# A change to a kernel

A Trainium2 kernel in raw Bass. Each change is traced through the code before it is run; then its result is given, and at the end why.

## The inputs

From the reference program:

~~~python
kernel_name = 'mk_conv_attn_hybrid_d2_conv_nchw96_f8f633'
~~~

The reference program's inputs, by name, type and shape:

~~~text
x: float32 [8, 96, 64, 64]
L0_conv_ln1_g: float32 [96]
L0_conv_ln1_b: float32 [96]
L0_conv_skip_scale: float32 [96]
L0_conv_ln2_g: float32 [96]
L0_conv_ln2_b: float32 [96]
L0_conv_skip_scale2: float32 [96]
L0_conv_in_proj_w: float32 [384, 96]
L0_conv_conv2d_w: float32 [192, 1, 3, 3]
L0_conv_conv2d_b: float32 [192]
L0_conv_x_proj_w: float32 [4, 38, 192]
L0_conv_dt_projs_w: float32 [4, 192, 6]
L0_conv_dt_projs_b: float32 [4, 192]
L0_conv_A_logs: float32 [768, 16]
L0_conv_Ds: float32 [768]
L0_conv_out_norm_g: float32 [192]
L0_conv_out_norm_b: float32 [192]
L0_conv_out_proj_w: float32 [96, 192]
L0_conv_cab_w1: float32 [32, 96, 3, 3]
L0_conv_cab_b1: float32 [32]
L0_conv_cab_w2: float32 [96, 32, 3, 3]
L0_conv_cab_b2: float32 [96]
L0_conv_ca_w1: float32 [3, 96, 1, 1]
L0_conv_ca_b1: float32 [3]
L0_conv_ca_w2: float32 [96, 3, 1, 1]
L0_conv_ca_b2: float32 [96]
L1_attn_Wqkv: float32 [96, 288]
L1_attn_bqkv: float32 [288]
L1_attn_Wff: float32 [96, 96]
L1_attn_bff: float32 [96]
L1_ffn_W1: float32 [384, 96]
L1_ffn_b1: float32 [384]
L1_ffn_W2: float32 [96, 384]
L1_ffn_b2: float32 [96]
~~~

## The kernel

This version passes the check below. Parts that the changes do not touch are left out, as marked.

~~~python
import concourse.bass as bass
import numpy as np
from concourse import mybir
from contextlib import ExitStack
F32 = mybir.dt.float32
BF16 = mybir.dt.bfloat16
F16 = mybir.dt.float16
F8 = mybir.dt.float8e5
ALU = mybir.AluOpType
ACT = mybir.ActivationFunctionType
AX_X = mybir.AxisListType.X
NB, C, H, W = 8, 96, 64, 64
L = H * W
DI = 2 * C
DA = 128
DR = DI - DA
NS = 16
RANK = 6
XR3 = 3 * (RANK + 2 * NS)
NDIR = 4
# ... lines 21 to 23 left out
GROUPS = 32
# ... lines 25 to 30 left out
CH = 512
NCH = L // CH
# ... lines 33 to 47 left out
POOLED = (2, 5, 7, 10, 13, 15)
NP = len(POOLED)
PRE_AT = 2
DT_AT = (7, 9, 11)
Y_AT = 5
LN_AT = 9
LN_EXP_SET = 6
def column_map():
    at, cols = 0, {}
    for name, shape in (
        ("conv_b", (2,)), ("conv_wr", (9,)), ("dt_b", (6,)), ("ln1", (2,)), ("on", (2, 2)),
# ... lines 59 to 61 left out
        ("ident", (128,)), ("ones_c", (C,)), ("ones_di", (128,)), ("block3", (C,)), ("groups", (GROUPS,)),
        ("minus_ab", (2,)), ("heads", (C,)), ("shifts", (C,)), ("eps", (1,)), ("one", (1,)),
# ... lines 64 to 68 left out
    at, cols = 0, {}
# ... lines 70 to 74 left out
    at, cols = 0, {}
# ... lines 76 to 79 left out
def build(nc, x, weights, phase_weights, setup_weights, out, gate_dram, gn_dram):
# ... lines 81 to 86 left out
    def put(name, shape, dt):
        size = int(np.prod(shape[1:])) * (4 if dt == F32 else 2 if dt in (BF16, F16) else 1)
        t = nc.alloc_sbuf_tensor_at(name, shape, dt, offset=place[0])
        place[0] += (size + 31) // 32 * 32
        return t
# ... lines 92 to 97 left out
    d_sum = put("d_sum", [128, 2], F32)
# ... lines 99 to 101 left out
    b2_q8 = put("b2_q8", [C, 1], F8)
    b1_q = put("b1_q", [128, MT], F32)
# ... lines 104 to 109 stand in the diff
    KB16 = L * 4
    B0 = 6 * KB16
    PADB = (PAD * PAD * 4 + 31) // 32 * 32
    B1, B2, C0 = B0 + PADB, B0 + 2 * PADB, B0 + 3 * PADB
    def big(name, slot, parts=128):
        return at(name, [parts, L], F32, slot)
    def col(name, p=128, i=None):
        first, shape = cols[name]
        ap = wt[0:p, first:first + int(np.prod(shape))]
        if len(shape) == 2:
            ap = ap.rearrange("p (a b) -> p a b", a=shape[0])
        if len(shape) == 3:
            ap = ap.rearrange("p (a b c) -> p a b c", a=shape[0], b=shape[1])
        return ap if i is None else ap[:, i:i + 1]
# ... lines 124 to 132 left out
    def scol(t, name, p=128):
        first, shape = scols[name]
        ap = t[0:p, first:first + int(np.prod(shape))]
        return ap.rearrange("p (a b) -> p a b", a=shape[0]) if len(shape) == 2 else ap
    x_tok = at("x_tok", [128, GROUPS, C], F32, B2 + 1536)
    x_nat = big("x_nat", C0 + 512, C)
# ... lines 139 to 142 left out
    rs1 = big("rs1", 5 * KB16, C)
    pad_a = at("pad_a", [128, PAD, PAD], F32, B0)
# ... lines 145 to 151 stand in the diff
    ur = big("ur", KB16)
    parts = at("parts", [XR3, NDIR, L], BF16, 2 * KB16)
# ... lines 154 to 156 left out
    ur_rows = at("ur_rows", [128, L // 2], F32, 2 * KB16 + HALF)
# ... lines 158 to 200 left out
    x3 = big("x3", 2 * KB16, C)
# ... lines 202 to 205 left out
    y16 = at("y16", [C, 2, CH], F16, B0 + 15 * KB1)
    y16b = at("y16b", [C, 2, CH], F16, B0 + 17 * KB1)
    q1 = at("q1", [C, 2, CH], F8, B0 + 19 * KB1)
    setup = at("setup", [128, n_scols], F32, 0)
    dt_r = at("dt_r", [XR3, 8, 128], F32, KB16)
    w_x3_sb = at("w_x3_sb", [128, post_col - x3_col], F32, 2 * KB16)
    w_x3_up = at("w_x3_up", [128, post_col - x3_col], F32, 3 * KB16)
    with ExitStack() as ctx:
        ps2 = [ctx.enter_context(nc.psum_tensor(f"ps{i}", [128, SC], F32)) for i in range(4)]
        ps = [[t[:, s * CH:(s + 1) * CH] for s in range(SLOTS)] for t in ps2]
        names = """w_loaded w_in_loaded post_w_loaded setup_act setup_dve setup_pool setup_d
        x_nat_in x_tok_in gn_stats gn_dve mean_mm gn_mm gn_act scales_ready x_turned gn_scaled gn_ready
        ln1_mean_mm ln1_centered ln1_squared ln1_var_mm ln1_log ln1_rsqrt ln1_unit ln1_ready pads_zero
        xi_mm xi_out mix_mm xr_out za_mm za_out zr_out halo_mm gn_stored gates_ready gates_stored
        conv_mm conv_taps u_ready conv_r conv_p conv_sum ur_ready ur_in xp_mm xp_hi xp_out xp_rest xp_mid xp_low
        parts_zero bc_stored parts_in
# ... lines 222 to 226 left out
        cpad_zero side_zero ln2_ready hs_zero cab1_mm sides_out side_mm gelu_out cab2_mm cb_out pooled ca1_mm ca1_out ca2_mm ca_ready
        x_back x1_skipped x2_ready
        t1_mean_mm t1_centered t1_squared t1_var_mm t1_log t1_rsqrt tn_ready tn_one kv_mm kv_copied kvt_mm
        kvt_out m_mm m_out f_mm f_out attn_mm x3_ready
        t2_mean_mm t2_centered t2_squared t2_var_mm t2_log t2_rsqrt q1_ready h_mm h_half h_biased h_quant
        y_mm y_half y_biased y_ready stored""".split()
        S = {n: ctx.enter_context(nc.semaphore(n)) for n in names}
        xv = x.rearrange("b c h w -> b c (h w)")
        xt = x.rearrange("b c h w -> b (c h w)").rearrange("b (g p c) -> (b g) p c", p=128, c=C)
        ov = out.rearrange("b c h w -> b c (h w)")
        def load_x(sp, b, nat_in, tok_in):
            sp.dma_start(x_nat[:, :], xv[bass.ds(b, 1)].rearrange("a c l -> (a c) l")).then_inc(nat_in, 16)
# ... lines 239 to 244 stand in the diff
                sp.dma_start(wt[:, :], weights).then_inc(S["w_loaded"], 16)
                sp.dma_start(setup[:, :], setup_weights).then_inc(S["w_loaded"], 16)
                sp.dma_start(w_x3_sb[:, :], phase_weights[:, x3_col:post_col]).then_inc(S["w_loaded"], 16)
                sp.dma_start(w_x3_up[DR:128, :], phase_weights[0:DR, x3_col:post_col]).then_inc(S["w_loaded"], 16)
                load_x(sp, 0, S["w_loaded"], S["w_loaded"])
                sp.wait_ge(S["w_loaded"], 80 + 16 * GROUPS)
# ... lines 251 to 260 stand in the diff
                                          scol(setup, "sel", XR3)[:, half, :].unsqueeze(2).broadcast_to([XR3, NS, 128]))
                src = scol(setup, "dt_w", XR3)
                nc.vector.tensor_copy(dt_w[:, 0, :, :], src).then_inc(S["setup_dve"], 1)
                dve.wait_ge(S["setup_dve"], 1)
                nc.vector.tensor_tensor(dt_r[:, :, :], src, dt_w[:, 0, :, :], ALU.subtract).then_inc(S["setup_dve"], 1)
                dve.wait_ge(S["setup_dve"], 2)
                nc.vector.tensor_copy(dt_w[:, 1, :, :], dt_r[:, :, :]).then_inc(S["setup_dve"], 1)
                dve.wait_ge(S["setup_dve"], 3)
                nc.vector.tensor_tensor(dt_w[:, 2, :, :], dt_r[:, :, :], dt_w[:, 1, :, :], ALU.subtract)
                nc.vector.tensor_reduce(d_sum[:, :], scol(setup, "ds"), AX_X, ALU.add).then_inc(S["setup_d"], 1)
                dve.wait_ge(S["setup_d"], 1)
                for i in range(2):
                    nc.vector.tensor_scalar(d_diag[:, i, :], col("ident"), d_sum[:, i:i + 1], None, ALU.mult)
                nc.vector.tensor_copy(w1_q[:, :], scol(setup, "w1_t", C), saturate=False)
                nc.vector.tensor_copy(w2_q[:, :, :], scol(setup, "w2_t"), saturate=False)
                nc.vector.tensor_copy(b1_q8[:, :], col("b1"), saturate=False).then_inc(S["setup_dve"], 1)
                nc.vector.tensor_copy(b2_q8[:, :], col("b2", C), saturate=False).then_inc(S["setup_dve"], 1)
                dve.wait_ge(S["setup_dve"], 5)
                nc.vector.tensor_copy(b1_q[:, :], b1_q8[:, :])
                nc.vector.tensor_copy(b2_q[:, :], b2_q8[:, :])
                dve.wait_ge(S["setup_act"], 1)
                nc.vector.tensor_scalar(a_neg[:, :, :], a_neg[:, :, :], -1.0, None, ALU.mult)
                dve.wait_ge(S["setup_pool"], 1)
                w3, w3_up = phase_col(w_x3_sb, "w_x3"), phase_col(w_x3_up, "w_x3")
                for g in range(2):
                    for order in range(2):
                        places = ((w3, order, order, 0, 128), (w3, 2 + order, 2, DR * order, DR * order + DR))
                        for from_, i, src, lo_p, hi_p in places + (((w3_up, 4, 2, DR, 128),) if order == 0 else ()):
                            for to, st, first, count in ((NS * g, 2 * g, 3 * NS * order, NS),
                                                         (C_ROW + NS * g, 2 * g + 1, 3 * NS * order, NS),
# ... lines 291 to 302 stand in the diff
            return slice(j * RPC + by, j * RPC + by + RPC) if isinstance(j, int) else bass.ds(j * RPC + by, RPC)
        def rc(ap):
            return ap.rearrange("p (r w) -> p r w", w=W)
        def staggered(*stages):
            for t in range(NCH + max(lag for lag, _ in stages)):
# ... lines 308 to 317 left out
        def ln_center(dve, j, src, bank, mean_mm, cen, centered):
            dve.wait_ge(mean_mm, j + 1)
            dve.tensor_tensor(cen[:, sl(j)], src[0:C, sl(j)], bank[0:C, :], ALU.subtract).then_inc(centered, 1)
# ... lines 321 to 323 left out
        def ln_root(act, j, bank, var_mm, root, logged, done, p=C):
            act.wait_ge(var_mm, j + 1)
            act.activation(root[:, sl(j)], bank[0:p, :], ACT.Ln, bias=col("eps", p)).then_inc(logged, 1)
            act.wait_ge(logged, j + 1)
            act.activation(root[:, sl(j)], root[:, sl(j)], ACT.Exp, scale=-0.5).then_inc(done, 1)
        def ln_unit(dve, j, cen, root, rooted, unit, done):
            dve.wait_ge(rooted, j + 1)
            dve.tensor_tensor(unit[0:C, sl(j)], cen[:, sl(j)], root[:, sl(j)], ALU.mult).then_inc(done, 1)
        def prep_a(img):
            bank = dict(zip(("turn0", "turn1", "mean", "za", "var", "halo", "xi", "mix"), sum(ps, [])))
            with nc.Block() as block:
                @block.sync
                def _(sp):
                    for to, from_, count in ((0, 0, 128 + DR), (128 + DR, 384, DR), (128 + 2 * DR, 128, DR),
                                             (128 + 3 * DR, 256, 128)):
                        sp.dma_start(w_in_sb[:, to:to + count], phase_weights[:, from_:from_ + count])\
                          .then_inc(S["w_in_loaded"], 16)
                    sp.wait_ge(S["gn_ready"], NCH)
                    sp.dma_start(gn_dram, gn_t[:, :]).then_inc(S["gn_stored"], 16)
                @block.gpsimd
                def _(pool):
                    pool.memset(pad_a[:, :, :], 0.0).then_inc(S["pads_zero"], 1)
                    pool.memset(pad_r[:, :, :], 0.0).then_inc(S["pads_zero"], 1)
                    for t in range(PE_TAPS):
                        pool.tensor_tensor(conv_diag[:, t, :], col("ident"), conv_w[:, t:t + 1].broadcast_to([128, 128]),
                                           ALU.mult)
# ... lines 350 to 361 stand in the diff
                                       scale=col("ln1", C, 0)).then_inc(S["ln1_ready"], 1)
                    def z_out(j):
                        act.wait_ge(S["za_mm"], j + 1)
                        act.copy(gate_a[:, sl(j)], bank["za"]).then_inc(S["za_out"], 1)
                        act.wait_ge(S["mix_mm"], j + 1)
                        p = slice(DR, 128) if j < NCH // 2 else slice(0, DR)
                        act.copy(gate_r[p, sl(j % (NCH // 2))], bank["mix"][p, :]).then_inc(S["zr_out"], 1)
                    staggered((1, lambda j: ln_square(act, j, cen1, S["ln1_centered"], sq1, S["ln1_squared"])),
                              (2, lambda j: ln_root(act, j, bank["var"], S["ln1_var_mm"], rs1, S["ln1_log"],
                                                    S["ln1_rsqrt"])),
# ... lines 372 to 400 stand in the diff
                        dve.tensor_tensor(four(gn_t[:, sl(j)]), four(gn_t[:, sl(j)]), shift, ALU.add)\
                           .then_inc(S["gn_ready"], 1)
                    def x_out(j):
# ... lines 404 to 406 left out
                        dve.tensor_copy(pad_a[:, rows(j, 1), 1:W + 1], rc(bank["xi"])).then_inc(S["xi_out"], 1)
                        dve.wait_ge(S["mix_mm"], j + 1)
                        p = slice(0, DR) if j < NCH // 2 else slice(DR, 128)
                        dve.tensor_copy(pad_r[p, rows(j % (NCH // 2), 1), 1:W + 1], rc(bank["mix"][p, :]))\
# ... lines 411 to 415 left out
                    staggered((0, normalise),
                              (1, lambda j: ln_center(dve, j, gn_t, bank["mean"], S["ln1_mean_mm"], cen1,
                                                      S["ln1_centered"])),
                              (3, lambda j: ln_unit(dve, j, cen1, rs1, S["ln1_rsqrt"], cen1, S["ln1_unit"])),
# ... lines 420 to 434 stand in the diff
                        for q in range(4):
                            mm = pe.transpose(bank[f"turn{j % 2}"][0:C, q * 128:(q + 1) * 128], x_tok[:, 4 * j + q, :],
# ... lines 437 to 442 stand in the diff
                        pe.matmul(bank["xi"], w_in[:, 0:128], cen1[:, sl(j)], start=True, stop=True)\
                          .then_inc(S["xi_mm"], 1)
                        wait_free(pe, S["xr_out"], j)
                        wait_free(pe, S["zr_out"], j)
                        pe.matmul(bank["mix"], low if j < NCH // 2 else up, cen1[:, sl(j)], start=True, stop=True)\
# ... lines 448 to 467 left out
        def to_rows(eng, o, part, g, kind):
# ... lines 469 to 471 left out
            return eng.dma_start(bc_dram[2 * g + kind, 1, :, part * (L // 2):(part + 1) * (L // 2)],
                                 xf_col[part][row:row + NS, :])
        def prep_b():
            xp_bank = [ps[2 + i // SLOTS][i % SLOTS] for i in range(2 * SLOTS)]
            conv_ring = (ps2[0], ps2[1], ps2[3])
            def conv_bank(i):
                return conv_ring[i % len(conv_ring)]
# ... lines 479 to 484 stand in the diff
                    sp.dma_start(gate_dram[DA:DI, L // 2:L], gate_r[0:DR, :]).then_inc(S["gates_stored"], 16)
                    sp.wait_ge(S["ur_ready"], 2)
                    half_of = ur[DR:128, :].rearrange("p (w h) -> p w h", h=H)
                    sp.dma_start(half_of[:, :, 0:HH], ur_cols[0:DR, :, :]).then_inc(S["ur_in"], 16)
                    sp.dma_start(half_of[:, :, HH:H], ur_cols[DR:128, :, :]).then_inc(S["ur_in"], 16)
                    sp.dma_start(ur[0:DR, 0:L // 2], ur_rows[0:DR, :]).then_inc(S["ur_in"], 16)
                    sp.dma_start(ur[0:DR, L // 2:L], ur_rows[DR:128, :]).then_inc(S["ur_in"], 16)
                    sp.wait_ge(S["xp_hi"], NCH)
                    for g in range(2):
                        to_parts(sp, 0, 0, g, hi).then_inc(S["parts_in"], 16)
                        to_parts_dt(sp, 0, 0, g, hi).then_inc(S["parts_in"], 16)
                    sp.wait_ge(S["xp_out"], NCH)
                    for g in range(2):
                        for kind in range(2):
                            to_rows(sp, 0, 0, g, kind).then_inc(S["bc_stored"], 16)
                    sp.wait_ge(S["xp_mid"], NCH)
                    for g in range(2):
                        to_parts(sp, 0, 1, g, mid).then_inc(S["parts_in"], 16)
                        to_parts_dt(sp, 0, 1, g, mid).then_inc(S["parts_in"], 16)
                    sp.wait_ge(S["xp_low"], NCH)
                    for g in range(2):
                        to_parts(sp, 0, 2, g, low).then_inc(S["parts_in"], 16)
                        to_parts_dt(sp, 0, 2, g, low).then_inc(S["parts_in"], 16)
                    sp.wait_ge(S["xp_out"], NCH + NCH // 2)
                    for g in range(2):
                        for kind in range(2):
                            to_rows(sp, 1, 0, g, kind).then_inc(S["bc_stored"], 16)
                    sp.wait_ge(S["gates_stored"], 48)
                    sp.wait_ge(S["bc_stored"], 8 * 16)
                    sp.wait_ge(S["parts_in"], 12 * 16)
                @block.gpsimd
                def _(pool):
                    def tap_times(t):
                        tap = pad_r[:, t // 3:t // 3 + POOL_ROWS, t % 3:t % 3 + W]
                        pool.tensor_scalar(rc(conv_tap[:, t % 2, :] if t else conv_acc[:, :]), tap,
                                           col("conv_wr")[:, t:t + 1], None, ALU.mult).then_inc(S["conv_p"], 1)
                    tap_times(0)
                    tap_times(1)
                    for t in range(1, 9):
                        if t > 1:
                            pool.wait_ge(S["conv_sum"], t - 1)
                        if t < 8:
                            tap_times(t + 1)
                        pool.wait_ge(S["conv_p"], t + 1)
                        pool.tensor_tensor(conv_acc[:, :], conv_acc[:, :], conv_tap[:, t % 2, :], ALU.add)\
                            .then_inc(S["conv_sum"], 1)
                    pool.wait_ge(S["ur_in"], 64)
                    pool.wait_ge(S["xp_mm"], NCH)
                    for k in (1, 3):
                        pool.memset(parts[0:6 * NS, k, :], 0.0).then_inc(S["parts_zero"], 1)
                @block.tensor
                def _(pe):
# ... lines 537 to 577 left out
                def _(act):
                    def u_out(i):
                        act.wait_ge(S["conv_taps"], (9 - PE_TAPS) * (i + 1))
                        act.activation(ua[:, i * SC:(i + 1) * SC], conv_bank(i)[:, :], ACT.Silu,
                                       bias=col("conv_b", 128, 0)).then_inc(S["u_ready"], 1)
# ... lines 583 to 587 left out
                    def ur_out(src, first, count):
                        bias = col("conv_b", 128, 1)
# ... lines 590 to 624 left out
                def _(dve):
                    def r_tap(t):
# ... lines 627 to 629 left out
                        if t == 0:
                            dve.tensor_scalar(acc, tap, weight, None, ALU.mult).then_inc(S["conv_r"], 1)
# ... lines 632 to 653 left out
                    def remainder(i):
# ... lines 655 to 659 left out
                        dve.tensor_tensor(rest[:, i % SLOTS, :], xp_bank[i % (2 * SLOTS)][0:PIECE, :],
                                          hi[o][:, sl(j)], ALU.subtract).then_inc(S["xp_rest"], 1)
# ... lines 662 to 671 left out
        def scan():
# ... lines 673 to 697 left out
            with nc.Block() as block:
                @block.sync
                def _(sp):
                    def spread_row(T, at, kind, n, dst, landed):
                        if T % 3 < 2:
                            sp.dma_start(dst, bc_dram[2 * (T // 3) + kind, T % 3, n:n + 1, span(at * SC, SC)]
                                         .broadcast_to([128, SC])).then_inc(S[landed], 16)
                        else:
                            for h in range(2):
                                sp.dma_start(dst[DR * h:DR * h + DR, :],
                                             bc_dram[2 * (T // 3) + kind, h, n:n + 1, span(at * SC, SC)]
                                             .broadcast_to([DR, SC])).then_inc(S[landed], 16)
# ... lines 710 to 739 left out
                def _(pe):
                    pe.sem_inc(S["summed"], CREDIT)
# ... lines 742 to 805 left out
                def _(act):
# ... lines 807 to 819 left out
                    def softplus_abs(T, g):
                        bias = col("dt_b", 128, T)
# ... lines 822 to 840 left out
                    def steps(T, c, previous, following):
                        g = c + T * NSC
                        for n in range(NS):
# ... lines 844 to 846 left out
                            act.activation(pb[n % 2][:, :] if n in POOLED else decay[:, n % 2, :], delta[:, :], ACT.Exp,
                                           scale=a_neg[:, T, n:n + 1]).then_inc(S["decayed"], 1)
# ... lines 849 to 877 left out
                def _(dve):
                    dve.sem_inc(S["scanned"], CREDIT)
# ... lines 880 to 885 left out
                    def softplus_high(g):
                        dve.wait_ge(S["dt_low"], g + 1)
                        dve.tensor_tensor(pc[:, :], relu_v[:, :], pc[:, :], ALU.subtract).then_inc(S["dt_high"], 1)
                    def softplus_sum(g):
                        dve.wait_ge(S["dt_high"], g + 1)
                        dve.wait_ge(S["dt_ln"], g + 1)
                        dve.tensor_tensor(pc[:, :], zexp[:, :], pc[:, :], ALU.add).then_inc(S["delta_sum"], 1)
# ... lines 893 to 935 left out
                    dve.tensor_tensor(du[:, :], pc[:, :], u_of(0, 0), ALU.mult).then_inc(S["du_ready"], 1)
                    each_chunk(steps)
                @block.gpsimd
                def _(pool):
                    pool.sem_inc(S["weighted"], CREDIT)
                    pool.sem_inc(S["dbu_pooled"], CREDIT)
                    def times_b(T, c, i):
                        g = c + T * NSC
                        pool.wait_ge(S["du_ready"], g + 1)
                        pool.wait_ge(S[f"b_in_{i % BRING}"], b_landed(T, c, i))
                        last = POOLED[i - BRING] if i >= BRING else POOLED[i - BRING] - NS
                        pool.wait_ge(S["scanned"], g * NS + last + 1 + CREDIT)
                        pool.tensor_tensor(dbu[:, i % BRING, :], b_sb[:, i % BRING, :], du[:, :], ALU.mult)\
                            .then_inc(S["dbu_pooled"], 1)
                    def steps(T, c, previous, following):
                        g = c + T * NSC
                        for n in range(NS):
                            if n + 2 in POOLED:
                                times_b(T, c, POOLED.index(n + 2))
                            pool.wait_ge(S["carried"], g * NS + n + 1 + CREDIT)
                            pool.wait_ge(S[f"c_in_{n % CRING}"], c_landed(T, c, n))
                            pool.tensor_tensor(state[:, slot(g, n), :], state[:, slot(g, n), :], c_sb[:, n % CRING, :],
                                               ALU.mult).then_inc(S["weighted"], 1)
                    each_chunk(steps)
        def post_a(img):
            bank = dict(zip(("yr", "on_mean", "on_var", "out", "ln2_mean", "ln2_var", "cab1_0", "cab1_1"),
                            sum(ps, [])))
            with nc.Block() as block:
                @block.sync
                def _(sp):
                    sp.dma_start(gate_a2[:, :], gate_dram[0:DA, :]).then_inc(S["back_in"], 16)
                    sp.dma_start(gate_r2[:, :], gate_dram[DA:DI, :]).then_inc(S["back_in"], 16)
                    sp.dma_start(gn_2[:, :], gn_dram).then_inc(S["back_in"], 16)
                    sp.dma_start(post_w[:, :], phase_weights[:, post_col:n_pcols]).then_inc(S["post_w_loaded"], 16)
                    sp.wait_ge(S["x1_ready"], NCH)
                    sp.dma_start(x_nat2[:, :], img(xv)).then_inc(S["x_back"], 16)
                @block.tensor
                def _(pe):
# ... lines 974 to 1002 left out
                    pe.wait_ge(S["post_w_loaded"], 16)
# ... lines 1004 to 1032 left out
                def _(act):
# ... lines 1034 to 1041 left out
                    def on_affine(j):
                        act.wait_ge(S["on_unit"], j + 1)
                        act.activation(ya[:, sl(j)], ya[:, sl(j)], ACT.Identity, bias=col("on")[:, 0, 1:2],
                                       scale=col("on")[:, 0, 0:1])
                        act.activation(yrc[:, sl(j)], yrc[:, sl(j)], ACT.Identity, bias=col("on", DR)[:, 1, 1:2],
                                       scale=col("on", DR)[:, 1, 0:1]).then_inc(S["on_affine"], 1)
                    def ln2_affine(j):
                        act.wait_ge(S["ln2_unit"], j + 1)
                        act.activation(cpad[:, rows(j, 1), :], rc(cen2[:, sl(j)]), ACT.Identity,
                                       bias=col("ln2", C, 1), scale=col("ln2", C, 0)).then_inc(S["ln2_ready"], 1)
# ... lines 1052 to 1069 left out
                    def cab2_out(j):
                        act.wait_ge(S["cab2_mm"], j + 1)
                        act.activation(cb[:, sl(j)], ps[0][j % 2][0:C, :], ACT.Identity,
                                       bias=col("cab2_b", C)).then_inc(S["cb_out"], 1)
                    staggered((1, gelu), (3, cab2_out))
                    act.wait_ge(S["ca1_mm"], 1)
                    act.activation(small[0:SQ3, 17:18], ps[1][0][0:SQ3, 0:1], ACT.Relu, bias=col("ca1_b", SQ3),
                                   scale=1.0 / L).then_inc(S["ca1_out"], 1)
                    act.wait_ge(S["ca2_mm"], 1)
                    act.activation(small[0:C, 18:19], ps[1][1][0:C, 0:1], ACT.Sigmoid,
                                   bias=col("ca2_b", C)).then_inc(S["ca_ready"], 1)
                @block.gpsimd
                def _(pool):
                    pool.wait_ge(S["gated"], NCH)
                    pool.memset(cpad[:, 0:1, :], 0.0).then_inc(S["cpad_zero"], 1)
                    pool.memset(cpad[:, H + 1:H + 2, :], 0.0).then_inc(S["cpad_zero"], 1)
                    pool.memset(hs[:, :, :], 0.0).then_inc(S["hs_zero"], 1)
                @block.vector
                def _(dve):
# ... lines 1089 to 1105 left out
                    def skip(j):
                        dve.wait_ge(S["out_mm"], j + 1)
                        dve.scalar_tensor_tensor(x1[:, sl(j)], gn_2[:, sl(j)], col("skip", C), bank["out"][0:C, :],
                                                 ALU.mult, ALU.add).then_inc(S["x1_ready"], 1)
# ... lines 1110 to 1114 left out
                    with dve.Fori(0, NCH) as j:
                        dve.scalar_tensor_tensor(x1[:, sl(j)], x1[:, sl(j)], col("skip2", C), x_nat2[:, sl(j)],
                                                 ALU.mult, ALU.add).then_inc(S["x1_skipped"], 1)
# ... lines 1118 to 1135 left out
                    dve.tensor_reduce(small[0:C, 16:17], small[0:C, 20:20 + NCH], AX_X, ALU.add)\
                       .then_inc(S["pooled"], 1)
        def post_b(img, b):
            bank = dict(zip(("t1_mean", "t1_var", "kv0", "kv1", "kvt", "m", "f"), sum(ps, [])))
            bank.update(zip(("attn", "t2_mean", "t2_var", "y", "h0", "h1", "h2"), sum(ps, [])))
            with nc.Block() as block:
                @block.sync
                def _(sp):
                    load_x(sp, sp.snap((b + 1) % NB), S["x_nat_in"], S["x_tok_in"])
                    with sp.Fori(0, 4) as i:
# ... lines 1146 to 1157 stand in the diff
                            for q in range(2):
                                t = 2 * i + q
# ... lines 1160 to 1163 left out
                    def kv_sum(j):
                        pe.wait_ge(S["kv_copied"], 2 * j + 2)
                        for t in range(4 * j, 4 * j + 4):
                            mm = pe.matmul(bank["kvt"][0:C, 0:C], kv[:, t, C:2 * C], kv[:, t, 0:C],
# ... lines 1168 to 1185 stand in the diff
                        pe.matmul(bank["attn"][0:C, :], f_sb[:, :], tn[:, sl(j)], start=True, stop=True)\
                          .then_inc(S["attn_mm"], 1)
# ... lines 1188 to 1193 left out
                    def back(j):
                        pe.wait_ge(S["h_quant"], j + 1)
                        wait_free(pe, S["y_half"], j)
# ... lines 1197 to 1199 left out
                        mm.then_inc(S["y_mm"], 1)
# ... lines 1201 to 1207 left out
                def _(act):
# ... lines 1209 to 1215 left out
                    staggered((0, lambda j: ln_square(act, j, cen3, S["t1_centered"], sq3, S["t1_squared"])),
                              (1, lambda j: ln_root(act, j, bank["t1_var"], S["t1_var_mm"], rs3, S["t1_log"],
                                                    S["t1_rsqrt"])),
# ... lines 1219 to 1224 stand in the diff
                        for m in range(MT):
                            act.wait_ge(S["h_mm"], j * MT + m + 1)
                            act.copy(h16[:, j % 2, m, :], bank[f"h{m}"]).then_inc(S["h_half"], 1)
                    def quantise(j):
                        act.wait_ge(S["h_biased"], j + 1)
                        if j >= 2:
                            act.wait_ge(S["y_mm"], j - 1)
                        act.activation(h8[:, j % 2, :, :], h16b[:, j % 2, :, :], ACT.Copy, saturate=False)\
                           .then_inc(S["h_quant"], 1)
                    def y_half(j):
                        act.wait_ge(S["y_mm"], j + 1)
                        if j >= 2:
                            act.wait_ge(S["y_biased"], j - 1)
                        act.copy(y16[:, j % 2, :], bank["y"][0:C, :]).then_inc(S["y_half"], 1)
# ... lines 1239 to 1243 left out
                def _(pool):
                    pool.memset(tn[C:C + 1, :], 1.0).then_inc(S["tn_one"], 1)
                @block.vector
                def _(dve):
                    def weigh(j):
# ... lines 1249 to 1251 left out
                        dve.scalar_tensor_tensor(x1[:, sl(j)], cb[:, sl(j)], small[0:C, 18:19], x1[:, sl(j)],
                                                 ALU.mult, ALU.add).then_inc(S["x2_ready"], 1)
                    staggered((0, weigh),
# ... lines 1255 to 1266 stand in the diff
                           .then_inc(S["x3_ready"], 1)
                    def quantised_input(j):
# ... lines 1269 to 1271 left out
                        dve.tensor_tensor(q1[:, j % 2, :], cen3[:, sl(j)], rs3[:, sl(j)], ALU.mult,
# ... lines 1273 to 1281 left out
                    def finish(j):
                        dve.wait_ge(S["y_half"], j + 1)
                        dve.tensor_scalar(y16b[:, j % 2, :], y16[:, j % 2, :], b2_q[:, 0:1], None, ALU.add)\
                           .then_inc(S["y_biased"], 1)
                        dve.wait_ge(S["y_biased"], j + 1)
                        dve.tensor_tensor(x3[:, sl(j)], x3[:, sl(j)], y16b[:, j % 2, :], ALU.add)\
                           .then_inc(S["y_ready"], 1)
# ... lines 1289 to 1292 left out
        with nc.Fori(0, NB) as b:
            def img(ap):
                return ap[bass.ds(b, 1)].rearrange("a c l -> (a c) l")
            prep_a(img)
            prep_b()
            scan()
            post_a(img)
            post_b(img, b)
            with nc.Block() as block:
# ... lines 1302 to 1308 stand in the diff
    scols, sn = setup_columns()
    pcols, pn = phase_columns()
# ... lines 1311 to 1313 left out
    def put(name, value, p0=0):
        t, (first, shape) = (wt, cols[name]) if name in cols else (wp, pcols[name]) if name in pcols else \
            (ws, scols[name])
        value = _np.asarray(value)
        t[p0:p0 + value.shape[0], first:first + int(_np.prod(shape))] = value.reshape(value.shape[0], -1)
# ... lines 1319 to 1330 left out
    ds = g["Ds"].reshape(NDIR, DI)
# ... lines 1332 to 1357 left out
    on = _np.zeros((128, 2, 2), _np.float32)
# ... lines 1359 to 1391 left out
    part = _np.where(row < 6 * NS, row // NS % 3, (row - 6 * NS) // RANK)
# ... lines 1393 to 1416 left out
~~~

## The check

Each version is built for the chip and then run in the instruction-level simulator with its race detector on. The run must end, and the outputs must be finite and agree with the reference within bounds. A version can fail by a data race, a semaphore race, a deadlock, NaN or inf, wrong values, a read of memory that it has not written, or a refusal by the build. The simulator fills memory that was never written with NaN and refuses most reads of bytes that still belong to an earlier tile. The race detector takes semaphore waits and drains, with what follows from them, as order. Queue order serves between TensorE's matmuls and transposes, except in the row-tile case below; on another engine it does not order a compute instruction's write after an earlier compute instruction's read, whatever the distance. It also counts as data races, when nothing orders them, two engines on one PSUM bank and 32-partition quadrant, reads included; two matmuls from different row tiles of one tiling mode into one bank and quadrant; and two Pool instructions in which different Q7 cores both read or both write the same 16 partitions, the cores being counted from each operand's start partition. A wait on an engine's compute instruction covers its earlier compute instructions. Most reads of SBUF or PSUM bytes last written under another tensor's name are refused, padding included.

## Change 1, to the kernel above

~~~diff
--- before.py
+++ after.py
@@ -104,6 +104,8 @@
     b2_q = put("b2_q", [C, 1], F32)
     carry = put("carry", [128, NS], F32)
     w_xp = put("w_xp", [128, 5, 128], F32)
+    gn_scale = put("gn_scale", [C, GROUPS], F32)
+    gn_shift = put("gn_shift", [C, GROUPS], F32)
     base = place[0]
     def at(name, shape, dt, offset):
         return nc.alloc_sbuf_tensor_at(name, shape, dt, offset=base + offset)
@@ -145,7 +147,7 @@
     pad_r = at("pad_r", [128, HH + 2, PAD], F32, B1)
     gate_a = big("gate_a", B2)
     gate_r = at("gate_r", [128, L // 2], F32, 4 * KB16)
-    gn_small = at("gn_small", [C, 64], F32, C0)
+    gn_work = at("gn_work", [C, 352], F32, B2 + 14336)
     conv_diag = at("conv_diag", [128, PE_TAPS, 128], F32, C0 + 512 + 20480)
     rest = at("rest", [PIECE, SLOTS, CH], F32, C0 + 512)
     ua = big("ua", 0)
@@ -239,6 +241,44 @@
             with sp.Fori(0, GROUPS) as g:
                 sp.dma_start(x_tok[:, bass.ds(g, 1), :].rearrange("p a c -> p (a c)"),
                              xt[bass.ds(b * GROUPS + g, 1)].rearrange("a p c -> (a p) c")).then_inc(tok_in, 16)
+        def ln_exp_tables(act):
+            act.add_instruction(mybir.InstLoadActFuncSet(name=nc.get_next_instruction_name(),
+                                                         act_func_set_id=LN_EXP_SET, ins=[], outs=[]))
+        gn_bank = ps[3][1]
+        def group_stats(dve):
+            for j in range(NCH):
+                dve.bn_stats(gn_work[:, 8 * j:8 * j + 6], x_nat[:, j * CH:(j + 1) * CH]).then_inc(S["gn_stats"], 1)
+            dve.wait_ge(S["gn_stats"], NCH)
+            stats = gn_work[:, 0:64].rearrange("p (j s) -> p j s", s=8)[:, :, 0:6]
+            dve.bn_aggr(gn_work[:, 64:66], stats).then_inc(S["gn_dve"], 1)
+        def group_mean(pe):
+            pe.wait_ge(S["gn_dve"], 1)
+            pe.matmul(gn_bank[0:C, 0:1], col("block3", C), gn_work[:, 64:65], start=True, stop=True)\
+              .then_inc(S["mean_mm"], 1)
+        def group_second(dve):
+            dve.wait_ge(S["mean_mm"], 1)
+            dve.tensor_tensor(gn_work[:, 66:67], gn_work[:, 64:65], gn_bank[0:C, 0:1], ALU.subtract)\
+               .then_inc(S["gn_dve"], 1)
+            dve.wait_ge(S["gn_dve"], 2)
+            dve.scalar_tensor_tensor(gn_work[:, 67:68], gn_work[:, 66:67], gn_work[:, 66:67], gn_work[:, 65:66],
+                                     ALU.mult, ALU.add).then_inc(S["gn_dve"], 1)
+            dve.wait_ge(S["gn_dve"], 3)
+            dve.tensor_copy(gn_work[:, 128:224], gn_work[:, 64:65].broadcast_to([C, C])).then_inc(S["gn_dve"], 1)
+            dve.tensor_copy(gn_work[:, 256:352], gn_work[:, 67:68].broadcast_to([C, C])).then_inc(S["gn_dve"], 1)
+        def group_rows(pe):
+            pe.wait_ge(S["gn_dve"], 5)
+            pe.matmul(gn_bank[0:C, 32:64], gn_work[:, 128:224], col("groups", C), start=True, stop=True)
+            pe.matmul(gn_bank[0:C, 64:96], gn_work[:, 256:352], col("groups", C), start=True, stop=True)\
+              .then_inc(S["gn_mm"], 1)
+        def group_root(act):
+            act.wait_ge(S["gn_mm"], 1)
+            act.activation(gn_scale[:, :], gn_bank[0:C, 64:96], ACT.Ln, bias=col("eps", C)).then_inc(S["gn_act"], 1)
+            act.wait_ge(S["gn_act"], 1)
+            act.activation(gn_scale[:, :], gn_scale[:, :], ACT.Exp, scale=-0.5).then_inc(S["gn_act"], 1)
+        def group_shift(dve):
+            dve.wait_ge(S["gn_act"], 2)
+            dve.scalar_tensor_tensor(gn_shift[:, :], gn_bank[0:C, 32:64], -1.0, gn_scale[:, :], ALU.mult, ALU.mult)\
+               .then_inc(S["scales_ready"], 1)
         with nc.Block() as block:
             @block.sync
             def _(sp):
@@ -251,10 +291,15 @@
             @block.scalar
             def _(act):
                 act.wait_ge(S["w_loaded"], 80 + 16 * GROUPS)
+                ln_exp_tables(act)
+                group_root(act)
                 nc.scalar.activation(a_neg[:, :, :], scol(setup, "a_log"), ACT.Exp).then_inc(S["setup_act"], 1)
             @block.vector
             def _(dve):
                 dve.wait_ge(S["w_loaded"], 80 + 16 * GROUPS)
+                group_stats(dve)
+                group_second(dve)
+                group_shift(dve)
                 nc.vector.tensor_copy(conv_w[:, :], scol(setup, "conv_w"))
                 for half in range(2):
                     nc.vector.tensor_copy(sel[:, :, half * 128:half * 128 + 128],
@@ -291,12 +336,20 @@
                                                          (DT0 + RANK * g, 2 * g + order, 6 * NS, RANK)):
                                 nc.vector.tensor_copy(w_xp[lo_p:hi_p, i, to:to + count],
                                                       from_[lo_p:hi_p, st, src, first:first + count])
+            @block.tensor
+            def _(pe):
+                pe.wait_ge(S["w_loaded"], 80 + 16 * GROUPS)
+                group_mean(pe)
+                group_rows(pe)
             @block.gpsimd
             def _(pool):
                 pool.memset(w_xp[:, :, :], 0.0).then_inc(S["setup_pool"], 1)
-        def ln_exp_tables(act):
-            act.add_instruction(mybir.InstLoadActFuncSet(name=nc.get_next_instruction_name(),
-                                                         act_func_set_id=LN_EXP_SET, ins=[], outs=[]))
+        with nc.Block() as block:
+            @block.sync
+            def _(sp):
+                for n in ("gn_stats", "gn_dve", "mean_mm", "gn_mm", "gn_act", "scales_ready"):
+                    sp.sem_clear(S[n])
+                sp.sem_inc(S["stored"], 64)
         def sl(j):
             return slice(j * CH, (j + 1) * CH) if isinstance(j, int) else bass.ds(j * CH, CH)
         def rows(j, by=0):
@@ -350,12 +403,6 @@
                 @block.scalar
                 def _(act):
                     ln_exp_tables(act)
-                    act.wait_ge(S["gn_mm"], 1)
-                    act.activation(gn_small[:, 0:32], bank["mix"][0:C, 32:64], ACT.Ln,
-                                   bias=col("eps", C)).then_inc(S["gn_act"], 1)
-                    act.wait_ge(S["gn_act"], 1)
-                    act.activation(gn_small[:, 0:32], gn_small[:, 0:32], ACT.Exp, scale=-0.5)\
-                       .then_inc(S["gn_act"], 1)
                     def affine(j):
                         act.wait_ge(S["ln1_unit"], j + 1)
                         act.activation(cen1[:, sl(j)], cen1[:, sl(j)], ACT.Identity, bias=col("ln1", C, 1),
@@ -372,29 +419,12 @@
                               (3, affine), (4, z_out))
                 @block.vector
                 def _(dve):
-                    for j in range(NCH):
-                        dve.bn_stats(rs1[:, 8 * j:8 * j + 6], x_nat[:, sl(j)]).then_inc(S["gn_stats"], 1)
-                    dve.wait_ge(S["gn_stats"], NCH)
-                    stats = rs1[:, 0:64].rearrange("p (j s) -> p j s", s=8)[:, :, 0:6]
-                    dve.bn_aggr(rs1[:, 64:66], stats).then_inc(S["gn_dve"], 1)
-                    dve.wait_ge(S["mean_mm"], 1)
-                    dve.tensor_tensor(rs1[:, 66:67], rs1[:, 64:65], bank["xi"][0:C, 0:1], ALU.subtract)\
-                       .then_inc(S["gn_dve"], 1)
-                    dve.wait_ge(S["gn_dve"], 2)
-                    dve.scalar_tensor_tensor(rs1[:, 67:68], rs1[:, 66:67], rs1[:, 66:67], rs1[:, 65:66],
-                                             ALU.mult, ALU.add).then_inc(S["gn_dve"], 1)
-                    dve.wait_ge(S["gn_dve"], 3)
-                    dve.tensor_copy(rs1[:, 128:224], rs1[:, 64:65].broadcast_to([C, C])).then_inc(S["gn_dve"], 1)
-                    dve.tensor_copy(rs1[:, 256:352], rs1[:, 67:68].broadcast_to([C, C])).then_inc(S["gn_dve"], 1)
-                    dve.wait_ge(S["gn_act"], 2)
-                    dve.scalar_tensor_tensor(gn_small[:, 32:64], bank["mix"][0:C, 0:32], -1.0, gn_small[:, 0:32],
-                                             ALU.mult, ALU.mult).then_inc(S["scales_ready"], 1)
-                    dve.wait_ge(S["scales_ready"], 1)
                     def normalise(j):
                         four = lambda ap: ap.rearrange("p (g t) -> p g t", g=4)
-                        scale = gn_small[:, 4 * j:4 * j + 4].unsqueeze(2).broadcast_to([C, 4, 128])
-                        shift = gn_small[:, 32 + 4 * j:36 + 4 * j].unsqueeze(2).broadcast_to([C, 4, 128])
+                        scale = gn_scale[:, 4 * j:4 * j + 4].unsqueeze(2).broadcast_to([C, 4, 128])
+                        shift = gn_shift[:, 4 * j:4 * j + 4].unsqueeze(2).broadcast_to([C, 4, 128])
                         dve.wait_ge(S["x_turned"], j + 1)
+                        dve.wait_ge(S["stored"], 16 * (j // 2 + 1))
                         dve.tensor_tensor(four(gn_t[:, sl(j)]), four(bank[f"turn{j % 2}"][0:C, :]), scale, ALU.mult)\
                            .then_inc(S["gn_scaled"], 1)
                         dve.wait_ge(S["gn_scaled"], j + 1)
@@ -420,15 +450,6 @@
                               (4, x_out))
                 @block.tensor
                 def _(pe):
-                    pe.wait_ge(S["gn_dve"], 1)
-                    pe.matmul(bank["xi"][0:C, 0:1], col("block3", C), rs1[:, 64:65], start=True, stop=True)\
-                      .then_inc(S["mean_mm"], 1)
-                    pe.wait_ge(S["gn_dve"], 5)
-                    pe.matmul(bank["mix"][0:C, 0:32], rs1[:, 128:224], col("groups", C), start=True, stop=True)
-                    pe.matmul(bank["mix"][0:C, 32:64], rs1[:, 256:352], col("groups", C), start=True, stop=True)\
-                      .then_inc(S["gn_mm"], 1)
-                    pe.wait_ge(S["scales_ready"], 1)
-                    pe.wait_ge(S["w_in_loaded"], 64)
                     w_in = w_in_sb[0:C, :]
                     def turn(j):
                         wait_free(pe, S["gn_scaled"], j, 2)
@@ -437,6 +458,8 @@
                                               col("ident"))
                         mm.then_inc(S["x_turned"], 1)
                     def in_proj(j):
+                        if j == 0:
+                            pe.wait_ge(S["w_in_loaded"], 64)
                         pe.wait_ge(S["ln1_ready"], j + 1)
                         low, up = w_in[:, 128:256], w_in[:, 128 + DR:256 + DR]
                         wait_free(pe, S["xi_out"], j)
@@ -479,6 +502,7 @@
             with nc.Block() as block:
                 @block.sync
                 def _(sp):
+                    sp.sem_clear(S["stored"])
                     sp.wait_ge(S["gates_ready"], NCH)
                     sp.dma_start(gate_dram[0:DA, :], gate_a[:, :]).then_inc(S["gates_stored"], 16)
                     sp.dma_start(gate_dram[DA:DI, 0:L // 2], gate_r[DR:128, :]).then_inc(S["gates_stored"], 16)
@@ -1146,12 +1170,13 @@
                         sp.wait_ge(S["y_ready"], (i + 1) * 2)
                         sp.dma_start(img(ov)[:, bass.ds(i * 2 * CH, 2 * CH)], x3[:, bass.ds(i * 2 * CH, 2 * CH)])\
                           .then_inc(S["stored"], 16)
-                    sp.wait_ge(S["stored"], 64)
                     sp.wait_ge(S["x_nat_in"], 16)
                     sp.wait_ge(S["x_tok_in"], 16 * GROUPS)
                 @block.tensor
                 def _(pe):
                     def kv_proj(j):
+                        if j == 0:
+                            pe.wait_ge(S["tn_one"], 1)
                         pe.wait_ge(S["tn_ready"], j + 1)
                         for i in (2 * j, 2 * j + 1):
                             wait_free(pe, S["kv_copied"], i, 2)
@@ -1168,18 +1193,19 @@
                                            start=(t == 0), stop=(t == GROUPS - 1))
                         if j == NCH - 1:
                             mm.then_inc(S["kvt_mm"], 1)
-                    pe.wait_ge(S["tn_one"], 1)
                     staggered((0, lambda j: ln_sum(pe, j, x2, S["x2_ready"], bank["t1_mean"], S["t1_centered"],
                                                    S["t1_mean_mm"])),
                               (1, lambda j: ln_sum(pe, j, sq3, S["t1_squared"], bank["t1_var"], S["t1_log"],
                                                    S["t1_var_mm"])),
                               (3, kv_proj), (4, kv_sum))
+                    group_mean(pe)
                     pe.wait_ge(S["kvt_out"], 1)
                     pe.matmul(bank["m"][0:C, 0:C], kv_m[:, :], col("w_ff", C), start=True, stop=True)\
                       .then_inc(S["m_mm"], 1)
                     pe.wait_ge(S["m_out"], 1)
                     pe.matmul(bank["f"][0:C + 1, 0:C], col("wq_t", C), m_sb[:, :], start=True, stop=True)\
                       .then_inc(S["f_mm"], 1)
+                    group_rows(pe)
                     pe.wait_ge(S["f_out"], 1)
                     def attend(j):
                         wait_free(pe, S["x3_ready"], j)
@@ -1219,6 +1245,7 @@
                               (3, kv_copy))
                     act.wait_ge(S["m_mm"], 1)
                     act.copy(m_sb[:, :], bank["m"][0:C, 0:C]).then_inc(S["m_out"], 1)
+                    group_root(act)
                     def half(j):
                         if j >= 2:
                             act.wait_ge(S["h_biased"], j - 1)
@@ -1255,12 +1282,16 @@
                               (0, lambda j: ln_center(dve, j, x2, bank["t1_mean"], S["t1_mean_mm"], cen3,
                                                       S["t1_centered"])),
                               (2, lambda j: ln_unit(dve, j, cen3, rs3, S["t1_rsqrt"], tn, S["tn_ready"])))
+                    dve.wait_ge(S["x_nat_in"], 16)
+                    group_stats(dve)
                     dve.wait_ge(S["kvt_mm"], 1)
                     dve.tensor_tensor(kv_m[:, :], bank["kvt"][0:C, 0:C], col("heads", C), ALU.mult)\
                        .then_inc(S["kvt_out"], 1)
+                    group_second(dve)
                     dve.wait_ge(S["f_mm"], 1)
                     dve.tensor_tensor(f_sb[:, :], bank["f"][0:C + 1, 0:C], col("bff_row", C + 1), ALU.add)\
                        .then_inc(S["f_out"], 1)
+                    group_shift(dve)
                     def attended(j):
                         dve.wait_ge(S["attn_mm"], j + 1)
                         dve.tensor_tensor(x3[:, sl(j)], x2[:, sl(j)], bank["attn"][0:C, :], ALU.add)\
@@ -1302,7 +1333,12 @@
                 @block.sync
                 def _(sp):
                     for n in names:
-                        sp.sem_clear(S[n])
+                        if n != "stored":
+                            sp.sem_clear(S[n])
+        with nc.Block() as block:
+            @block.sync
+            def _(sp):
+                sp.wait_ge(S["stored"], 64)
 def pack(inputs):
     import numpy as _np
     cols, n = column_map()
~~~

### Trace

1. Hunks in order.
 - Adds persistent `gn_scale` and `gn_shift`, [96,32] F32, 128 B each.
 - Replaces `gn_small` by `gn_work`, [96,352] F32 at `B2 + 14336`.
 - Adds `group_stats/mean/second/rows/root/shift` on `gn_bank = ps[3][1]`, and moves `ln_exp_tables` up.
 - Setup runs the chain for image 0. A new block clears six semaphores and adds 64 to `stored`.
 - prep_a loses the chain on ACT, DVE and PE. `normalise` gains a wait on `stored`. The `w_in_loaded` wait moves into `in_proj(0)`.
 - prep_b clears `stored`.
 - post_b drops the SP wait for `stored`, moves the `tn_one` wait, and interleaves the chain.
 - The final clear skips `stored`, and a wait for 64 follows the loop.

2. Does `gn_work` hit its neighbours? `x_tok` starts at B2+1536 and holds 32*96*4 = 12288 B, so it ends at B2+13824. `gn_work` takes 1408 B, B2+14336 to B2+15744. PAD = 66 gives PADB = 17424 rounded to 17440, so `x_nat` starts at B2+17440+512 = B2+17952. Both are clear. `gate_a` covers this range but is written in prep_a and read out in prep_b. `y16`, `y16b` and `q1` end at B0+20480, while B2 is B0+34880. Placements of kv, tn, m_sb and others are left out, so an unseen overlap cannot be excluded.

3. Is each byte of `gn_work` written under its name before a read? `bn_stats` writes 8j..8j+5 for j = 0, 3, 7, that is up to column 61. The view reads 0:6 of each eight, so gaps 6 and 7 are never read. `bn_aggr` writes 64:66; 66, 67, 128:224 and 256:352 are written before their readers. `gn_scale` is filled by Ln and rewritten by Exp, `gn_shift` by `group_shift`. All reads have writers.

4. Count `gn_dve`: aggregate 1, subtract 2, square 3, copies 4 and 5. PE waits 1, writes `gn_bank[0:C,0:1]` and raises `mean_mm`. DVE waits `mean_mm`, which also carries the aggregate's completion. It then waits 2 and 3 before each dependent op. PE waits 5 before `group_rows`, so DVE's read of column 0 is finished. ACT reads 64:96 after `gn_mm`; DVE reads 32:64 only after `gn_act` 2, after ACT's bank read. No two engines meet in the bank within the chain.

5. Is bank ps[3][1] free in post_b? `sum(ps, [])` has eight entries. The first dict names seven, t1_mean to f; the second also names seven, attn to h2. The eighth, ps[3][1], has no user. In prep_a it is "mix", in a later block. In `group_rows` both matmuls have start=True. The PSUM page of the Trainium skill says that clears bits over the bank, not data, and neither group accumulates afterwards. The results stay.

6. Operand rules: `group_shift` has one PSUM tensor, an immediate and one SBUF tensor; `group_second` has one PSUM input. All SBUF operands start at partition 0. The PSUM writes are fp32 matmuls. Legal.

7. Deadlock in setup? DVE: stats, wait `mean_mm`; PE gives it after `gn_dve` 1. PE waits 5; DVE supplies it with no other wait on another engine. ACT waits `gn_mm`, then raises `gn_act` twice; DVE goes on. ACT then raises `setup_act`, awaited later by DVE. The chain runs.

8. Deadlock in post_b? PE finishes `kv_sum`, then waits `gn_dve` 1. DVE reaches the aggregate after its staggered loop and `x_nat_in` 16, whose DMA SP issues first in the block. PE then waits `kvt_out`, given by DVE after `kvt_mm`, already issued. `m_mm`, `m_out` and `f_mm` follow. DVE's `group_second` needs only `mean_mm`. PE's `group_rows` waits 5, which DVE gives before waiting `f_mm`. ACT's `group_root` waits `gn_mm`, and `group_shift` waits `gn_act` 2. No cycle.

9. Does `x_nat` hold the next image when post_b reads it? `x_nat_in` has one DMA of 16 in the block, so 16 is the total. The old code kept `x_nat` alive to prep_a, so its bytes already had to survive post_b.

10. Removed waits. `scales_ready` no longer guards `normalise`; the consumer is now in a later block, after DVE itself wrote the shift. `w_in_loaded` 64 comes before `in_proj(0)`, the first printed `w_in` use; the transposes read `x_tok` and `ident`. `tn_one` precedes the first kv matmul on the same PE queue, and the earlier `ln_sum` calls take x2 and sq3.

11. Clears. Setup leaves gn_stats 8, gn_dve 5, and so on; the separate block clears them before post_b reuses them. Each later image clears them at its end. In prep_a nothing now waits on them.

12. `stored`: image 0 starts at 64, so waits 16 for j=0, 48 for j=4 and 64 for j=7 pass. prep_b clears it after prep_a's DVE waited 64. post_b adds 4*16. The end clear omits it. Image 1 waits 16, 16, 32, 32, 48, 48, 64, 64. The last image ends with the wait for 64 after the loop. Counts agree.

13. What may be overwritten while the stores still read `x3` at 2*KB16? Chunk j of `gn_t` is gated by store j//2, which covers chunks 2i and 2i+1, so the gate suits a `gn_t` placed on x3. The definitions of gn_t, cen1 and w_in_sb are left out. The pads are at B0 and B1, `gate_r` at 4*KB16 and `rs1` at 5*KB16, all elsewhere.

14. Can `stored` >= 16 be met by other increments? The four stores go out on SP as `y_ready` reaches 2, 4, 6, 8, with no wait between them. The DMA page of the Trainium skill says completion is not FIFO and that a shared semaphore can reach 16 before the first DMA is done. On silicon this is a true weakness at 16, 32 and 48. Whether the race detector counts single-queue DMA increments as unordered is not shown. All four come from one issuer and one queue in a fixed order, so no second engine feeds the wait. This stays open and is the largest risk.

15. Tables: `ln_exp_tables` precedes `group_root` in setup. In post_b `ln_root` used Ln and Exp just before, with only `copy` printed between; the skill calls copy a filler present in every set. Values equal the former computation.

16. Weighing: buffers, banks, counts and waits close where printed. The riskiest access is `normalise` writing `gn_t` over bytes that the image stores still read, closed by `dve.wait_ge(S["stored"], 16 * (j // 2 + 1))` if increments of one queue are taken in order. If they are not, a semaphore race is met first, at image 1. The forecast is a narrow pass.

Verdict before the run: it passes the check (chance of passing: 60 in 100).

### Result

The version failed with a semaphore race.

~~~text
SemaphoreRace: DVE (I-443) waits for semaphore $254 stored >= 16, which can be met by SP (I-11627) (incremented it to 16) and also by SP (I-11627) (incremented it to 64): on hardware the wait may pass after either.
~~~

## Trying a fix

Step 14 already found this fault. The two SP (I-11627) entries are passes of the one image store in `sp.Fori(0, 4)`, raising `stored` to 16 and 64. DVE (I-443) is `normalise` waiting for 16. Only 64 counts every store, so the gate must ask for 64.

~~~diff
--- before.py
+++ after.py
@@ -425,5 +425,5 @@
                         shift = gn_shift[:, 4 * j:4 * j + 4].unsqueeze(2).broadcast_to([C, 4, 128])
                         dve.wait_ge(S["x_turned"], j + 1)
-                        dve.wait_ge(S["stored"], 16 * (j // 2 + 1))
+                        dve.wait_ge(S["stored"], 64)
                         dve.tensor_tensor(four(gn_t[:, sl(j)]), four(bank[f"turn{j % 2}"][0:C, :]), scale, ALU.mult)\
                            .then_inc(S["gn_scaled"], 1)
~~~

Image 0 gets 64 from `sp.sem_inc`; later images get it from four stores, all of which the wait now counts. The partial waits at 16, 32 and 48 all go, and the clear in prep_b still follows. No new cycle arises, since the stores need nothing from prep_a, and no space is added. The weight against is a hidden data race: the places of `w_in_sb` and other left-out buffers against `x3` or `gn_work` are unseen. Chance of passing: 74 in 100.

The patched version passed the check.

The pass confirms that waiting for the full count ends the race; the patched version was not run on a chip. It cures the fault but orders more than needed: chunk 0 of `gn_t` now waits for all four stores, so the chunk-by-chunk gate is given up. "so the gate must ask for 64" is too strong: SP could instead await each store's count before issuing the next.

## Why change 1 failed

By the DMA page of the Trainium skill, DMAs in flight that share a semaphore can fill a partial count together; only their total shows that a given one has landed. The earlier kernel awaited that total on SP inside post_b.

A chip would likely be harmed too (not run): DVE could write `gn_t` while a store still reads `x3`. That the two overlap is inferred from the chunk numbers of the gate; the definition of `gn_t` is not printed.

The trace in hindsight. Step 14 reached the right place and quoted the right DMA rule, then softened it with "no second engine feeds the wait". That is false of the DMA engines: one queue's DMAs can be spread over up to 16 of them, which finish independently. The check does not ask that the increments come from different engines, and its queue order, which serves between TensorE instructions, does not order these stores' increments. Step 16 rested its pass on "if increments of one queue are taken in order", the order that the DMA page denies.

What step 14 says of the issue holds and decides the case: SP has no wait on `stored` between the stores. Step 13's "the gate suits" matched chunk numbers to counts without asking which store each 16 came from. Step 12's counts are arithmetically right but prove only that the waits end. The printed loop and the partial thresholds were enough to forecast a semaphore race.

To carry over. When a change replaces a wait for the total of several DMAs on one semaphore with waits for partial counts, check each DMA that a wait does not count: its increments must be ordered after that wait, or after the increments that the wait counts, for instance because the issuer awaited them first. If neither holds, the partial count is not a safe threshold, even with one issuing engine and one queue.
